# A change to a kernel

A Trainium2 kernel in raw Bass. Each change is traced through the code before it is run; then its result is given, and at the end why.

## The inputs

From the reference program:

~~~python
kernel_name = 'mk_gnn_resnorm_d4_gnn_r8_2cb5a8'
~~~

The reference program's inputs, by name, type and shape:

~~~text
x: float32 [6250, 128]
src: int32 [206250]
dst: int32 [206250]
edge_attr_64: float32 [206250, 64]
edge_type_3: int32 [206250]
edge_weight: float32 [206250]
node_type_3: int32 [6250]
L0_gnn_W_e: float32 [3, 128, 128]
L0_gnn_b_e: float32 [3, 128]
L0_gnn_W_n: float32 [3, 128, 512]
L0_gnn_b_n: float32 [3, 128]
L1_gnn_weight: float32 [128, 128]
L1_gnn_bias: float32 [128]
L3_gnn_weight: float32 [128, 128]
L3_gnn_weight_edge: float32 [64, 128]
L3_gnn_bias: float32 [128]
~~~

## The kernel

This version passes the check below. Parts that the changes do not touch are left out, as marked.

~~~python
from contextlib import ExitStack
import concourse.bass as bass
from concourse import mybir
F32 = mybir.dt.float32
I32 = mybir.dt.int32
I16 = mybir.dt.int16
BF16 = mybir.dt.bfloat16
ALU = mybir.AluOpType
ACT = mybir.ActivationFunctionType
AX = mybir.AxisListType
P = 128
N, E, D, T, FE = 6250, 206250, 128, 3, 64
NB = -(-N // P)
NFULL = N // P
NREST = N - NFULL * P
NP = NB * P
NO_NODE = NP
EC = E // P
# ... lines 19 to 29 stand in the diff
SSTEPS = C // (SU * SQ)
assert SSTEPS * SU * SQ == C
KEY, DST, WGT, SRCF, SLOC, POS2, IDX0 = range(7)
NF = 7
KT = 8192
assert KT > NP + P
R_DLOC, R_WGT, R_SRCF, R_SLOC, R_POS2 = range(5)
# ... lines 37 to 44 stand in the diff
def at_least(eng, sem, value):
    if not isinstance(value, int) or value > 0:
        eng.wait_ge(sem, value)
def in_steps(eng, n, body):
# ... lines 49 to 54 stand in the diff
        ctx.enter_context(nc.allow_non_contiguous_dma(reason="node types, leftover edges"))
        def sb(name, cols, dt=F32, rows=P):
            return ctx.enter_context(nc.sbuf_tensor(name, [rows, cols], dt))
        def sem(name):
            return ctx.enter_context(nc.semaphore(name))
        def sems(name, n):
            return [sem(f"{name}{i}") for i in range(n)]
        edge_fields = nc.dram_tensor("edge_fields", (EPAD, NF), F32, kind="Internal").ap()
        edge_feats = nc.dram_tensor("edge_feats", (EPAD, FE), F32, kind="Internal").ap()
        sorted_msgs = nc.dram_tensor("sorted_msgs", (P, TP * MW), F32, kind="Internal").ap()
        typed_msgs = nc.dram_tensor("typed_msgs", (NP, T * D), F32, kind="Internal").ap()
        table2 = nc.dram_tensor("table2", (NP, D), F32, kind="Internal").ap()
        table3 = nc.dram_tensor("table3", (NP, D), F32, kind="Internal").ap()
        X = sb("X", NB * D)
        X3 = X[:, :].rearrange("p (b f) -> p b f", b=NB)
        ident = sb("ident", P)
        before = sb("before", P)
        ones = sb("ones", P)
# ... lines 73 to 87 left out
        bucket_of = [sb(f"bucket_of{i}", NG, I32, rows=1) for i in range(2)]
        start_of = sb("start_of", NG, I32, rows=1)
        node0 = sb("node0", NG)
        is_sorted = sb("is_sorted", 2, I32, rows=1)
        R = sb("R", TP * NR)
        R3 = R[:, :].rearrange("p (t r) -> p t r", r=NR)
# ... lines 94 to 102 left out
        ps = [ctx.enter_context(nc.psum_tensor(f"ps{i}", [P, 512], F32)) for i in range(8)]
# ... lines 104 to 106 left out
        for _ in range(4):
# ... lines 108 to 113 left out
        buckets = []
        for _ in range(2):
# ... lines 116 to 119 left out
        for _ in range(2):
# ... lines 121 to 123 left out
        for _ in range(2):
# ... lines 125 to 128 left out
        sfeat, _ = cut(C * NF, SQ * SU * FE)
        sfeat4 = sfeat.rearrange("p (q u r) -> p q u r", q=SQ, u=SU)
        sfield, _ = cut(C * NF + SQ * SU * FE, SQ * SU * NF)
        sfield4 = sfield.rearrange("p (q u r) -> p q u r", q=SQ, u=SU)
        sidx, _ = cut(C * NF + SQ * SU * (FE + NF), SQ * SU)
# ... lines 134 to 140 left out
        iota_g = room(NG)
        past = room(NG)
# ... lines 143 to 147 left out
        e0f = room(NG)
        Tb = [small[:, i * NB:(i + 1) * NB] for i in range(2)]
        groups_i = small[:, 2 * NB:3 * NB].bitcast(I32)
# ... lines 151 to 156 left out
        endcol = small[:, 11 * NB:11 * NB + 4]
        viol = small[:, 12 * NB:12 * NB + 4]
# ... lines 159 to 165 left out
        s_v1 = sem("s_v1")
# ... lines 167 to 171 left out
        s_pastp = sem("s_pastp")
        s_viol = sem("s_viol")
        s_violp = sem("s_violp")
# ... lines 175 to 183 left out
        with nc.Block() as block:
# ... lines 185 to 208 left out
            def _(pool):
# ... lines 210 to 217 left out
                pool.affine_select(out=ident[:, :], in_=ident[:, :], compare_op=ALU.not_equal, fill=1.0,
                                   base=0, pattern=[[-1, P]], channel_multiplier=1).then_inc(s_cst, 1)
                pool.affine_select(out=before[:, :], in_=before[:, :], compare_op=ALU.is_gt, fill=0.0,
                                   base=0, pattern=[[1, P]], channel_multiplier=-1).then_inc(s_cst, 1)
# ... lines 222 to 258 left out
            def _(pe):
                pe.wait_ge(s_w, 16 * 9)
                pe.wait_ge(s_cst, 7)
                for t in range(T):
                    pe.transpose(ps[0][:, t * D:(t + 1) * D], wenat[:, t, :], ident[:, :]).then_inc(s_wT, 1)
                for c in range(T + 1):
                    for t in range(T):
                        pe.transpose(ps[1 + c][:, t * D:(t + 1) * D], wnat[:, t, c * D:(c + 1) * D],
                                     ident[:, :]).then_inc(s_wT, 1)
                pe.transpose(ps[5][:, 0:FE], w3es[:, :], ident[0:FE, 0:FE]).then_inc(s_wT, 1)
                pe.wait_ge(s_wTe, T + 3)
                pe.matmul(ps[6][0:FE, 0:D], w3eT[:, :], w3s[:, :], start=True, stop=True).then_inc(s_wT, 1)
                pe.wait_ge(s_wTe, T + 4)
                def pair(i, n=2):
                    for k in range(n):
                        pe.wait_ge(s_xs, i * 2 + (k + 1))
                        pe.transpose(ps[k][:, 0:P], xsts[k], ident[:, :]).then_inc(s_xT, 1)
                    for k in range(n):
# ... lines 277 to 279 left out
                        pe.matmul(ps[6 + k][:, 0:T * D], ones[0:1, :], be_row[:, :], start=False, stop=True).then_inc(s_m, 1)
                in_steps(pe, NB // 2, pair)
                pair(NB // 2, 1)
                for k in range(2):
                    pe.wait_ge(s_tot, k + 1)
                    pe.matmul(ps[2 + k][:, 0:NB], before[:, :], Tb[k], start=True, stop=True).then_inc(s_pref, 1)
                    pe.matmul(ps[2 + k][:, 64:64 + NB], ones[:, :], Tb[k], start=True, stop=True).then_inc(s_pref, 1)
                    pe.wait_ge(s_end, k + 1)
# ... lines 288 to 297 stand in the diff
                    n[0] += 1
                    ins.then_inc(s_v1, 1)
                    return n[0]
                def link(ins):
                    dve.wait_ge(s_v1, do(ins))
                return n, do, link
            def place(dve, do, link, bkt, base):
                link(dve.memset(pos, float(OUTSIDE)))
                masked, scanned, picked = {}, {}, {}
                for b in range(NB + 2):
                    if b < NB:
                        if b >= 2:
                            dve.wait_ge(s_v1, picked[b - 2])
                        masked[b] = do(dve.tensor_scalar(masks[b % 2], bkt, float(b), None, ALU.is_equal))
                    if 1 <= b <= NB:
                        dve.wait_ge(s_v1, masked[b - 1])
                        scanned[b - 1] = do(dve.tensor_tensor_scan(scans[(b - 1) % 2], masks[(b - 1) % 2], masks[(b - 1) % 2],
                                                                   base[:, b - 1:b], ALU.add, ALU.bypass))
                        dve.wait_ge(s_v1, scanned[b - 1])
                        picked[b - 1] = do(dve.copy_predicated(pos, masks[(b - 1) % 2], scans[(b - 1) % 2]))
                dve.wait_ge(s_v1, picked[NB - 1])
            steps_done = [0]
            @block.vector
            def _(dve):
                n, do, link = count_on(dve)
# ... lines 323 to 333 left out
                dve.memset(f3[:, :, POS2:POS2 + 1], float(OUTSIDE)).then_inc(s_fillf, 1)
# ... lines 335 to 356 left out
                for k, bkt in enumerate((dbkt, sbkt)):
                    tot, end, base = Tb[k], ends[k], bases[k]
                    last = [0, 0]
                    for b in range(NB):
                        at_least(dve, s_v1, last[b % 2])
                        last[b % 2] = do(dve.tensor_scalar(masks[b % 2], bkt, float(b), 0.0, ALU.is_equal, ALU.add,
                                                           accum_out=tot[:, b:b + 1]))
                    dve.wait_ge(s_v1, n[0])
                    dve.sem_inc(s_tot, 1)
                    dve.wait_ge(s_pref, 2 * k + 2)
# ... lines 367 to 373 stand in the diff
                    if k:
                        link(dve.scalar_tensor_tensor(base, starts, float(GE), ps[2 + k][:, 0:NB], ALU.mult, ALU.add))
                    else:
                        link(dve.tensor_copy(viol[:, 2:3], total[:, 0:1]))
                        link(dve.tensor_copy(groups_f, total))
                        link(dve.tensor_tensor_scan(base, groups_f, groups_f, 0.0, ALU.add, ALU.bypass))
                        link(dve.tensor_tensor(base, base, groups_f, ALU.subtract))
                        link(dve.scalar_tensor_tensor(ahead, starts, -float(GE), base, ALU.mult, ALU.add))
                        link(dve.memset(steps_[:, NB - 1:NB], 0.0))
                        link(dve.tensor_tensor(steps_[:, 0:NB - 1], ahead[:, 1:NB], ahead[:, 0:NB - 1], ALU.subtract))
                        link(dve.tensor_tensor(base, base, ps[2 + k][:, 0:NB], ALU.add))
                    dve.sem_inc(s_end, 1)
                    dve.wait_ge(s_endT, 2 * k + 2)
                    do(dve.tensor_copy(endcol[0:NB, k:k + 1], ps[4][0:NB, 0:1]))
# ... lines 388 to 402 stand in the diff
                link(dve.tensor_scalar(u_i, t_i, P - 1, None, ALU.bitwise_and))
                link(dve.tensor_scalar(t_i, t_i, 7, None, ALU.logical_shift_right))
                link(dve.tensor_copy(pos, u_i))
# ... lines 406 to 412 stand in the diff
        s_fields = sem("s_fields")
        s_sfeat = sems("s_sfeat", SQ)
        s_sextra = sem("s_sextra")
        s_sfield = sems("s_sfield", SQ)
        s_srow = sems("s_srow", SQ)
        attr_main = attr[0:MAIN, :].rearrange("(p c) f -> p (c f)", p=P)
        with nc.Block() as block:
            @block.sync
            def _(sp):
                given = sp.value_load(is_sorted[0:1, 0:1], min_val=0, max_val=1)
                with sp.If(given == 1):
                    sp.dma_start(edge_fields[0:MAIN, :].rearrange("(p c) r -> p (c r)", p=P),
                                 Fc[:, 0:EC * NF]).then_inc(s_fields, 16)
                    sp.dma_start(edge_fields[MAIN:E, :], F3[0:EREST, EC, :]).then_inc(s_fields, 16)
                    sp.wait_ge(s_fields, 32)
                with sp.If(given == 0):
                    def step(i, last=False):
                        for h in range(SQ):
                            at_least(sp, s_srow[h], i * (2 * 16 * SU))
                            n = SU - 1 if last and h == SQ - 1 else SU
                            sp.dma_start(sfeat4[:, h, 0:n, :],
                                         attr_main[:, bass.ds(i * (SQ * SU * FE) + h * (SU * FE), n * FE)]
                                         .rearrange("p (u f) -> p u f", u=n)).then_inc(s_sfeat[h], 16)
# ... lines 436 to 440 left out
                    sp.dma_start(sfeat4[0:EREST, SQ - 1, SU - 1, :], attr[MAIN:E, :]).then_inc(s_sextra, 16)
            @block.vector
            def _(dve):
                given = dve.value_load(is_sorted[0:1, 0:1], min_val=0, max_val=1)
                with dve.If(given == 0):
                    n, do, link = count_on(dve, steps_done[0])
# ... lines 447 to 450 left out
                    def step(i):
                        for h in range(SQ):
                            at_least(dve, s_srow[h], i * (2 * 16 * SU))
                            dve.tensor_copy(sfield4[:, h, :, :], F3[:, bass.ds(i * (SQ * SU) + h * SU, SU), :]).then_inc(s_sfield[h], 1)
                            dve.tensor_copy(sidx3[:, h, :], pos.bitcast(I32)[:, bass.ds(i * (SQ * SU) + h * SU, SU)]).then_inc(s_sfield[h], 1)
                    in_steps(dve, SSTEPS, step)
            @block.gpsimd
            def _(pool):
                given = pool.value_load(is_sorted[0:1, 0:1], min_val=0, max_val=1)
                with pool.If(given == 0):
                    beyond = pool.to_reg(E - 1)
                    def step(i, last=False):
                        for h in range(SQ):
                            pool.wait_ge(s_sfeat[h], i * 16 + 16)
                            pool.wait_ge(s_sfield[h], i * 2 + 2)
                            if last and h == SQ - 1:
                                pool.wait_ge(s_sextra, 16)
                            pool.sem_inc(s_turn, 1)
                            for u in range(SU):
                                for table, ring in ((edge_feats, sfeat4), (edge_fields, sfield4)):
                                    pool.indirect_dma_start(
                                        out=table, out_offset=bass.IndirectOffsetOnAxis(ap=sidx3[:, h, u:u + 1], axis=0),
                                        in_=ring[:, h, u, :], in_offset=None,
                                        bounds_check=beyond, oob_is_err=False).then_inc(s_srow[h], 16)
# ... lines 475 to 480 left out
        acc, at = cut(0, NB * T * P)
        fld4, at = cut4(at, NF)
        fld4i = fld4.bitcast(I32)
        rel, at = cut(at, Q * U)
        rel3 = rel.rearrange("p (q u) -> p q u", q=Q)
        got4, at = cut4(at, D)
# ... lines 487 to 525 stand in the diff
                given = sp.value_load(is_sorted[0:1, 0:1], min_val=0, max_val=1)
                sp.dma_start(edge_feats[0:MAIN, :].rearrange("(p c) f -> p (c f)", p=P), attr_main,
# ... lines 528 to 565 stand in the diff
                dve.memset(fill2, 0.0).then_inc(s_fill2, 1)
                dve.wait_ge(s_fill2, 1)
# ... lines 568 to 599 stand in the diff
            return v.unsqueeze(2).to_broadcast([P, NB, D])
        def wide(v):
            return v.rearrange("p (b f) -> p b f", b=NB)
        def sum_of_squares(dve, link, h3, sq3, to):
            link(dve.tensor_tensor(sq3, h3, h3, ALU.mult))
            link(dve.tensor_reduce(out=to, in_=sq3, axis=AX.X, op=ALU.add))
# ... lines 606 to 623 left out
            def link(self, ins):
                self.n += 1
                ins.then_inc(self.v, 1)
                self.dve.wait_ge(self.v, self.n)
# ... lines 628 to 634 left out
        h4, sq4, S = (cut(i * NB * D, NB * D)[0] for i in range(3))
# ... lines 636 to 642 left out
        S = cut(NB * D, NB * D)[0]
# ... lines 644 to 693 left out
        with nc.Block() as block:
# ... lines 695 to 767 left out
            def _(act):
                for k, f, i, o, kw in chain.jobs:
                    act.wait_ge(chain.ask, k)
                    act.activation(o, i, f, **kw).then_inc(chain.did, 1)
                    if k == 1:
                        act.wait_ge(s_x1, 1)
                        def bucket(b):
                            at_least(act, s_xT5, b)
                            act.copy(xst4, X[:, bass.ds(b * D, D)]).then_inc(s_xs5, 1)
                            act.wait_ge(s_xT5, b + 1)
                            act.copy(xTs4, ps[0][:, 0:P]).then_inc(s_xTe5, 1)
                            act.wait_ge(s_o5, b + 1)
                            act.copy(S[:, bass.ds(b * D, D)], ps[1][:, 0:D]).then_inc(s_S5, 1)
                        in_steps(act, NB, bucket)
            @block.tensor
            def _(pe):
                def bucket(b):
                    at_least(pe, s_S5, b)
                    pe.wait_ge(s_xs5, b + 1)
                    pe.transpose(ps[0][:, 0:P], xst4, ident[:, :]).then_inc(s_xT5, 1)
                    pe.wait_ge(s_xTe5, b + 1)
                    pe.matmul(ps[1][:, 0:D], xTs4, w1s[:, :], start=True, stop=True).then_inc(s_o5, 1)
                in_steps(pe, NB, bucket)
        kept4, at = cut4(2 * NB * D, NR)
        hotw4, at = cut4(at, P)
        hotT4, at = cut4(at, P)
        msg4, at = cut4(at, MW)
        mrow, at = cut(at, Q * U)
# ... lines 796 to 886 stand in the diff
        hot74, at = cut4(at, P)
        s_zero7 = sem("s_zero7")
        s_rec7 = sems("s_rec7", Q)
        iota_u = iota[:, 0:P].unsqueeze(1).to_broadcast([P, U, P])
        def hot_of(col):
            return col.unsqueeze(2).to_broadcast([P, U, P])
# ... lines 893 to 926 stand in the diff
        sq83, h83 = wide(sq8), wide(h8)
        agg7 = acc7.rearrange("p (b f) -> p b f", b=NB)
# ... lines 929 to 932 left out
        with nc.Block() as block:
# ... lines 934 to 964 left out
            def _(sp):
                sp.wait_ge(s_y8, 1)
                sp.dma_start(table2.rearrange("(b p) f -> p b f", p=P), wide(y)).then_inc(s_st8, 16)
                sp.wait_ge(s_st8, 16)
        AW9 = D + 1
        acc9, at = cut(0, NB * AW9)
        got94, at = cut4(at, AW9)
        hot94, at = cut4(at, P)
        gidx, at = cut(at, Q * U)
# ... lines 974 to 1025 stand in the diff
        s_x3 = sem("s_x3")
        with nc.Block() as block:
            @block.vector
# ... lines 1029 to 1045 left out
            def _(sp):
                sp.wait_ge(s_x3, 1)
                sp.dma_start(table3.rearrange("(b p) f -> p b f", p=P), X3).then_inc(s_st10, 16)
                sp.wait_ge(s_st10, 16)
        accN, at = cut(0, NB * P)
        accE, at = cut(at, NB * P)
        got114, at = cut4(at, D)
        hot114, at = cut4(at, P)
        feat4, at = cut4(at, FE)
        gidx, at = cut(at, Q * U)
        gidx3 = gidx.bitcast(I32).rearrange("p (q u) -> p q u", q=Q)
        s_zero11 = sem("s_zero11")
        s_feat11 = sems("s_feat11", Q)
        with nc.Block() as block:
            @block.sync
# ... lines 1061 to 1101 stand in the diff
        n_st = cut(4 * NB * P, P)[0]
        e_st = cut(4 * NB * P + P, P)[0]
        s_st12 = sem("s_st12")
# ... lines 1105 to 1162 left out
~~~

## The check

Each version is built for the chip and then run in the instruction-level simulator with its race detector on. The run must end, and the outputs must be finite and agree with the reference within bounds. A version can fail by a data race, a semaphore race, a deadlock, NaN or inf, wrong values, a read of memory that it has not written, or a refusal by the build. The simulator fills memory that was never written with NaN and refuses most reads of bytes that still belong to an earlier tile.

## Change 1, to the kernel above

~~~diff
--- before.py
+++ after.py
@@ -19,11 +19,13 @@
 MAIN = EC * P
 EREST = E - MAIN
 C = EC + 1
-U, Q = 4, 4
+U, Q = 2, 8
 GE = U * P
 NG = -(-((E + NB * (GE - 1)) // GE) // Q) * Q
 TP = NG * U
 STEPS = NG // Q
+HG = NG // 2
+assert HG <= 512 and GE & (GE - 1) == 0
 EPAD = E + GE
 OUTSIDE = 1 << 22
 SU, SQ = 13, 4
@@ -37,8 +39,6 @@
 NR = 5
 MONE, MLOC = D, D + 1
 MW = D + 2
-FILL = 16
-assert TP % FILL == 0 and TP // FILL == STEPS
 EPS = 1e-5
 MIN_NORM = 1e-15
 MAX_NORM = 1.0 - 0.004
@@ -49,6 +49,10 @@
     body(0)
     with eng.Fori(1, n, 1) as i:
         body(i)
+def in_groups(eng, step):
+    step(0)
+    with eng.Fori(Q, NG - Q + 1, Q) as g0:
+        step(g0)
 def build(nc, x, src, dst, attr, etype, weight, ntype, w_e, b_e, w_n, b_n, w1, b1, w3, w3e, b3, out):
     ctx = ExitStack()
     with ctx:
@@ -288,10 +292,13 @@
                     pe.transpose(ps[4][0:NB, 0:P], ends[k], ident[:, :]).then_inc(s_endT, 1)
                     pe.transpose(ps[4][0:NB, P:2 * P], steps_, ident[:, :]).then_inc(s_endT, 1)
                     pe.wait_ge(s_past, k + 1)
-                    pe.matmul(ps[5][:, 0:NG], ones[0:NB, :], past[0:NB, :], start=True, stop=True).then_inc(s_pastp, 1)
-                    pe.matmul(ps[2 + k][0:1, 0:NG], endcol[0:NB, 2:3], past[0:NB, :], start=True, stop=True).then_inc(s_pastp, 1)
+                    for j in range(2):
+                        half = past[0:NB, j * HG:(j + 1) * HG]
+                        pe.matmul(ps[4 + j][:, 0:HG], ones[0:NB, :], half, start=True, stop=True).then_inc(s_pastp, 1)
+                        if not k:
+                            pe.matmul(ps[2 + j][0:1, 0:HG], endcol[0:NB, 2:3], half, start=True, stop=True).then_inc(s_pastp, 1)
                 pe.wait_ge(s_viol, 1)
-                pe.matmul(ps[4][0:1, 0:1], viol[:, 0:1], ones[:, 0:1], start=True, stop=True).then_inc(s_violp, 1)
+                pe.matmul(ps[3][0:1, 0:1], viol[:, 0:1], ones[:, 0:1], start=True, stop=True).then_inc(s_violp, 1)
             def count_on(dve, start=0):
                 n = [start]
                 def do(ins):
@@ -367,7 +374,7 @@
                     total = ps[2 + k][:, 64:64 + NB]
                     link(dve.tensor_scalar(groups_f, total, float(GE - 1), None, ALU.add))
                     link(dve.tensor_copy(groups_i, groups_f))
-                    link(dve.tensor_scalar(groups_i, groups_i, 9, None, ALU.logical_shift_right))
+                    link(dve.tensor_scalar(groups_i, groups_i, GE.bit_length() - 1, None, ALU.logical_shift_right))
                     link(dve.tensor_copy(groups_f, groups_i))
                     link(dve.tensor_tensor_scan(end, groups_f, groups_f, 0.0, ALU.add, ALU.bypass))
                     link(dve.tensor_tensor(starts, end, groups_f, ALU.subtract))
@@ -388,15 +395,16 @@
                     link(dve.tensor_copy(endcol[0:NB, 2:3], ps[4][0:NB, P:P + 1]))
                     link(dve.tensor_scalar(past[0:NB, :], iota_g[0:NB, :], endcol[0:NB, k:k + 1], None, ALU.is_ge))
                     dve.sem_inc(s_past, 1)
-                    dve.wait_ge(s_pastp, 2 * k + 2)
-                    do(dve.tensor_scalar(bucket_of[k][:, :], ps[5][0:1, 0:NG], float(NB - 1), None, ALU.min))
-                    if not k:
-                        do(dve.tensor_scalar(node0[:, :], ps[5][:, 0:NG], float(NB - 1), float(P), ALU.min, ALU.mult))
-                        link(dve.scalar_tensor_tensor(e0f[0:1, :], iota_g[0:1, :], float(GE), ps[2][0:1, 0:NG],
-                                                      ALU.mult, ALU.add))
-                        link(dve.tensor_scalar(start_of[:, :], e0f[0:1, :], float(E), None, ALU.min))
-                    else:
-                        dve.wait_ge(s_v1, n[0])
+                    dve.wait_ge(s_pastp, 4 + 2 * k)
+                    for j in range(2):
+                        half = slice(j * HG, (j + 1) * HG)
+                        do(dve.tensor_scalar(bucket_of[k][:, half], ps[4 + j][0:1, 0:HG], float(NB - 1), None, ALU.min))
+                        if not k:
+                            do(dve.tensor_scalar(node0[:, half], ps[4 + j][:, 0:HG], float(NB - 1), float(P), ALU.min, ALU.mult))
+                            link(dve.scalar_tensor_tensor(e0f[0:1, half], iota_g[0:1, half], float(GE), ps[2 + j][0:1, 0:HG],
+                                                          ALU.mult, ALU.add))
+                            link(dve.tensor_scalar(start_of[:, half], e0f[0:1, half], float(E), None, ALU.min))
+                    dve.wait_ge(s_v1, n[0])
                 place(dve, do, link, sbkt, bases[1])
                 t_i, u_i = tmp.bitcast(I32), scans[1].bitcast(I32)
                 link(dve.tensor_scalar(t_i, pos, -1.0, None, ALU.add))
@@ -406,7 +414,7 @@
                 link(dve.tensor_copy(scans[1], t_i))
                 link(dve.scalar_tensor_tensor(F3[:, :, POS2], pos, float(TP), scans[1], ALU.mult, ALU.add))
                 dve.wait_ge(s_violp, 1)
-                link(dve.tensor_scalar(is_sorted[:, 0:1], ps[4][0:1, 0:1], 0.0, None, ALU.is_equal))
+                link(dve.tensor_scalar(is_sorted[:, 0:1], ps[3][0:1, 0:1], 0.0, None, ALU.is_equal))
                 steps_done[0] = n[0]
         s_turn = sem("s_turn")
         s_placed = sem("s_placed")
@@ -487,39 +495,53 @@
         hot4, at = cut4(at, T * P)
         FILL2 = 8
         fill2, at = cut(at, FILL2 * MW)
-        s_hot = sems("s_hot", Q)
-        s_mm = sems("s_mm", Q)
-        s_acc = sems("s_acc", Q)
+        s_hot = sem("s_hot")
+        s_mm = sem("s_mm")
+        s_acc = sem("s_acc")
+        s_kept = sem("s_kept")
+        s_rel = sem("s_rel")
         s_fld = sems("s_fld", Q)
-        s_kept = sems("s_kept", Q)
         s_got = sems("s_got", Q)
-        s_rel = sems("s_rel", Q)
         s_zero = sem("s_zero")
         s_fill2 = sem("s_fill2")
         s_fills2 = sem("s_fills2")
         s_feats = sem("s_feats")
         s_feats2 = sem("s_feats2")
         typed_rows = typed_msgs.rearrange("n (t f) -> (n t) f", t=T)
-        def sums_up(dve, k, h, i, acc_at, part_of, base):
-            b = dve.value_load(bucket_of[k][0:1, bass.ds(i * Q + h, 1)], min_val=0, max_val=NB - 1)
-            dve.wait_ge(s_mm[h], i + (1 + base))
-            at_least(dve, s_acc[h - 1] if h else s_acc[Q - 1], i + (1 + base) if h else i + base)
-            last = None
-            for a, part in zip(acc_at(b), part_of(h)):
-                last = dve.tensor_tensor(a, part, a, ALU.add)
-            last.then_inc(s_acc[h], 1)
-        LAG = 2
-        def hot_then_add(dve, one_hot, add):
-            def step(i):
+        def arrived(g0, per=16, base=0):
+            return g0 * (per // Q) + (per + base * STEPS * per)
+        def slot_free(eng, done, g, base=0):
+            at_least(eng, done, g + (1 - Q + base))
+        def buckets_at(engine, table, first, n):
+            _, values = nc.values_load_multi_w_load_instructions(table[0:1, bass.ds(first, n)], engines=(engine,),
+                                                                 min_val=0, max_val=NB - 1)
+            return values
+        LAG = Q // 2
+        def two_steps(eng, engine, table, first, second):
+            def step(g0):
+                peeled = isinstance(g0, int)
+                buckets = None
+                if table is not None:
+                    buckets = buckets_at(engine, table, 0 if peeled else g0 - LAG, LAG if peeled else Q)
+                    if peeled:
+                        buckets = [None] * LAG + list(buckets)
                 for h in range(Q):
-                    one_hot(i, h)
-                    if h >= LAG:
-                        add(i, h - LAG)
-                    elif not isinstance(i, int) or i > 0:
-                        add(i - 1, h + Q - LAG)
-            in_steps(dve, STEPS, step)
-            for h in range(Q - LAG, Q):
-                add(STEPS - 1, h)
+                    first(g0 + h, g0, h)
+                    if h >= LAG or not peeled:
+                        second(g0 + (h - LAG), (h - LAG) % Q, buckets[h] if buckets else None)
+            in_groups(eng, step)
+            buckets = buckets_at(engine, table, NG - LAG, LAG) if table is not None else [None] * LAG
+            for h in range(LAG):
+                second(NG - LAG + h, Q - LAG + h, buckets[h])
+        def hot_then_add(dve, table, one_hot, parts, base):
+            def add(g, h, b):
+                dve.wait_ge(s_mm, g + (1 + base))
+                at_least(dve, s_acc, g + base)
+                last = None
+                for a, part in parts(b, h):
+                    last = dve.tensor_tensor(a, part, a, ALU.add)
+                last.then_inc(s_acc, 1)
+            two_steps(dve, mybir.EngineType.DVE, table, one_hot, add)
         with nc.Block() as block:
             @block.sync
             def _(sp):
@@ -528,38 +550,38 @@
                              cond=given).then_inc(s_feats, 16)
                 sp.dma_start(edge_feats[MAIN:E, :], attr[MAIN:E, :], cond=given).then_inc(s_feats2, 16)
                 sp.wait_ge(s_fill2, 2)
-                def step(i):
+                def step(g0):
                     for h in range(Q):
-                        e0 = sp.value_load(start_of[0:1, bass.ds(i * Q + h, 1)], min_val=0, max_val=E)
-                        at_least(sp, s_mm[h], i)
-                        at_least(sp, s_kept[h], i)
+                        e0 = sp.value_load(start_of[0:1, bass.ds(g0 + h, 1)], min_val=0, max_val=E)
+                        slot_free(sp, s_mm, g0 + h)
+                        slot_free(sp, s_kept, g0 + h)
                         sp.dma_start(fld4[:, h, :, :], edge_fields[bass.ds(e0, GE), :]
                                      .rearrange("(p u) r -> p u r", u=U)).then_inc(s_fld[h], 16)
                     for k in range(2):
-                        sp.dma_start(sorted_msgs[:, bass.ds(i * (2 * FILL2 * MW) + k * FILL2 * MW, FILL2 * MW)],
+                        sp.dma_start(sorted_msgs[:, bass.ds(g0 * (U * MW) + k * FILL2 * MW, FILL2 * MW)],
                                      fill2).then_inc(s_fills2, 16)
-                in_steps(sp, STEPS, step)
+                in_groups(sp, step)
                 sp.wait_ge(s_fills2, 32 * STEPS)
             @block.gpsimd
             def _(pool):
-                def step(i):
+                def step(g0):
                     for h in range(Q):
-                        pool.wait_ge(s_fld[h], i * 16 + 16)
-                        at_least(pool, s_mm[h], i)
+                        pool.wait_ge(s_fld[h], arrived(g0))
+                        slot_free(pool, s_mm, g0 + h)
                         pool.sem_inc(s_turn, 1)
                         for u in range(U):
                             pool.indirect_dma_start(
                                 out=got4[:, h, u, :], out_offset=None, in_=typed_rows,
                                 in_offset=bass.IndirectOffsetOnAxis(ap=fld4i[:, h, u, IDX0:IDX0 + 1], axis=0)
                             ).then_inc(s_got[h], 16)
-                in_steps(pool, STEPS, step)
+                in_groups(pool, step)
             @block.scalar
             def _(act):
-                def step(i):
+                def step(g0):
                     for h in range(Q):
-                        act.wait_ge(s_fld[h], i * 16 + 16)
-                        act.copy(R3[:, bass.ds(i * (Q * U) + h * U, U), R_WGT:NR], fld4[:, h, :, WGT:POS2 + 1]).then_inc(s_kept[h], 1)
-                in_steps(act, STEPS, step)
+                        act.wait_ge(s_fld[h], arrived(g0))
+                        act.copy(R3[:, bass.ds(g0 * U + h * U, U), R_WGT:NR], fld4[:, h, :, WGT:POS2 + 1]).then_inc(s_kept, 1)
+                in_groups(act, step)
             @block.vector
             def _(dve):
                 f2 = fill2.rearrange("p (u r) -> p u r", u=FILL2)
@@ -568,32 +590,31 @@
                 dve.memset(f2[:, :, MLOC:MLOC + 1], -1.0).then_inc(s_fill2, 1)
                 dve.memset(acc, 0.0).then_inc(s_zero, 1)
                 dve.wait_ge(s_zero, 1)
-                def one_hot(i, h):
-                    dve.wait_ge(s_fld[h], i * 16 + 16)
-                    at_least(dve, s_mm[h], i)
-                    first = node0[:, bass.ds(i * Q + h, 1)]
-                    dve.tensor_scalar(R3[:, bass.ds(i * (Q * U) + h * U, U), R_DLOC], fld4[:, h, :, DST], first, None, ALU.subtract)
-                    dve.tensor_scalar(rel3[:, h, :], fld4[:, h, :, KEY], first, None, ALU.subtract).then_inc(s_rel[h], 1)
-                    dve.wait_ge(s_rel[h], i + 1)
+                def one_hot(g, g0, h):
+                    dve.wait_ge(s_fld[h], arrived(g0))
+                    slot_free(dve, s_mm, g)
+                    first = node0[:, bass.ds(g, 1)]
+                    dve.tensor_scalar(rel3[:, h, :], fld4[:, h, :, KEY], first, None, ALU.subtract).then_inc(s_rel, 1)
+                    dve.tensor_scalar(R3[:, bass.ds(g0 * U + h * U, U), R_DLOC], fld4[:, h, :, DST], first, None, ALU.subtract)
+                    dve.wait_ge(s_rel, g + 1)
                     for u in range(U):
                         last = dve.tensor_scalar(hot4[:, h, u, :], iota[:, :], rel3[:, h, u:u + 1], None, ALU.is_equal)
-                    last.then_inc(s_hot[h], 1)
-                def add(i, h):
-                    sums_up(dve, 0, h, i, lambda b: [acc[:, bass.ds(b * (T * P), T * P)]],
-                            lambda h: [ps[h][:, 0:T * P]], 0)
-                hot_then_add(dve, one_hot, add)
+                    last.then_inc(s_hot, 1)
+                def parts(b, h):
+                    return [(acc[:, bass.ds(b * (T * P), T * P)], ps[h][:, 0:T * P])]
+                hot_then_add(dve, bucket_of[0], one_hot, parts, 0)
             @block.tensor
             def _(pe):
-                def step(i):
+                def step(g0):
                     for h in range(Q):
-                        pe.wait_ge(s_hot[h], i + 1)
-                        pe.wait_ge(s_got[h], i * (16 * U) + 16 * U)
-                        at_least(pe, s_acc[h], i)
+                        pe.wait_ge(s_hot, g0 + (h + 1))
+                        pe.wait_ge(s_got[h], arrived(g0, 16 * U))
+                        slot_free(pe, s_acc, g0 + h)
                         for u in range(U):
                             last = pe.matmul(ps[h][:, 0:T * P], got4[:, h, u, :], hot4[:, h, u, :],
                                              start=(u == 0), stop=(u == U - 1))
-                        last.then_inc(s_mm[h], 1)
-                in_steps(pe, STEPS, step)
+                        last.then_inc(s_mm, 1)
+                in_groups(pe, step)
         def sm(i):
             return small[:, i * NB:(i + 1) * NB]
         def along(v):
@@ -796,91 +817,84 @@
         mrow3 = mrow.rearrange("p (q u) -> p q u", q=Q)
         midx, at = cut(at, Q * U)
         midx3 = midx.bitcast(I32).rearrange("p (q u) -> p q u", q=Q)
-        s_one6 = sem("s_one6")
-        s_keep6 = sems("s_keep6", Q)
-        s_hot6 = sems("s_hot6", Q)
-        s_fld6 = sems("s_fld6", Q)
-        s_T6 = sems("s_T6", Q)
-        s_Te6 = sems("s_Te6", Q)
-        s_G6 = sems("s_G6", Q)
-        s_Ge6 = sems("s_Ge6", Q)
-        s_row6 = sems("s_row6", Q)
+        s_ones5 = sem("s_ones5")
+        s_keep_w = sem("s_keep_w")
+        s_hot_w = sem("s_hot_w")
+        s_fld_w = sem("s_fld_w")
+        s_turned = sem("s_turned")
+        s_turnedc = sem("s_turnedc")
+        s_msg = sem("s_msg")
+        s_msgc = sem("s_msgc")
+        s_row_w = sems("s_row_w", Q)
         msg_rows = sorted_msgs.rearrange("p (t r) -> (p t) r", r=MW)
+        def row_written(eng, g0, h):
+            at_least(eng, s_row_w[h], g0 * (16 * U // Q))
         with nc.Block() as block:
             @block.vector
             def _(dve):
-                dve.memset(msg4[:, :, :, MONE], 1.0).then_inc(s_one6, 1)
-                def step(i):
+                dve.memset(msg4[:, :, :, MONE], 1.0).then_inc(s_ones5, 1)
+                def step(g0):
                     for h in range(Q):
-                        at_least(dve, s_T6[h], i)
-                        at_least(dve, s_row6[h], i * (16 * U))
-                        dve.tensor_copy(kept4[:, h, :, :], R3[:, bass.ds(i * (Q * U) + h * U, U), :]).then_inc(s_keep6[h], 1)
-                        dve.wait_ge(s_keep6[h], i * 2 + 1)
+                        slot_free(dve, s_turned, g0 + h)
+                        row_written(dve, g0, h)
+                        dve.tensor_copy(kept4[:, h, :, :], R3[:, bass.ds(g0 * U + h * U, U), :]).then_inc(s_keep_w, 1)
+                        dve.wait_ge(s_keep_w, g0 * 2 + (2 * h + 1))
                         dve.tensor_scalar(mrow3[:, h, :], kept4[:, h, :, R_DLOC], P - 0.5, float(OUTSIDE),
-                                          ALU.is_gt, ALU.mult).then_inc(s_keep6[h], 1)
+                                          ALU.is_gt, ALU.mult).then_inc(s_keep_w, 1)
                         for u in range(U):
                             last = dve.tensor_scalar(hotw4[:, h, u, :], iota[:, 0:P], kept4[:, h, u, R_DLOC:R_DLOC + 1],
                                                      kept4[:, h, u, R_WGT:R_WGT + 1], ALU.is_equal, ALU.mult)
-                        last.then_inc(s_hot6[h], 1)
-                        dve.wait_ge(s_keep6[h], i * 2 + 2)
+                        last.then_inc(s_hot_w, 1)
+                        dve.wait_ge(s_keep_w, g0 * 2 + (2 * h + 2))
                         dve.tensor_tensor(midx3[:, h, :], mrow3[:, h, :], kept4[:, h, :, R_POS2], ALU.add)
-                        dve.tensor_copy(msg4[:, h, :, MLOC], kept4[:, h, :, R_SLOC]).then_inc(s_fld6[h], 1)
-                in_steps(dve, STEPS, step)
-            def turn_then_take(eng, turn, take):
-                def step(i):
-                    for h in range(Q):
-                        turn(i, h)
-                        if h:
-                            take(i, h - 1)
-                        elif not isinstance(i, int) or i > 0:
-                            take(i - 1, Q - 1)
-                in_steps(eng, STEPS, step)
-                take(STEPS - 1, Q - 1)
+                        dve.tensor_copy(msg4[:, h, :, MLOC], kept4[:, h, :, R_SLOC]).then_inc(s_fld_w, 1)
+                in_groups(dve, step)
+            def turned_part(h):
+                return ps[h][:, 0:U * P]
+            def message_part(h):
+                return ps[h][:, U * P:U * P + U * D]
             @block.tensor
             def _(pe):
-                def turn(i, h):
-                    pe.wait_ge(s_hot6[h], i + 1)
-                    at_least(pe, s_Te6[h], i)
+                def turn(g, g0, h):
+                    pe.wait_ge(s_hot_w, g + 1)
+                    slot_free(pe, s_msgc, g)
                     for u in range(U):
-                        last = pe.transpose(ps[h][:, u * P:(u + 1) * P], hotw4[:, h, u, :], ident[:, :])
-                    last.then_inc(s_T6[h], 1)
-                def take(i, h):
-                    b = pe.value_load(bucket_of[0][0:1, bass.ds(i * Q + h, 1)], min_val=0, max_val=NB - 1)
-                    pe.wait_ge(s_Te6[h], i + 1)
-                    at_least(pe, s_Ge6[h], i)
+                        last = pe.transpose(turned_part(h)[:, u * P:(u + 1) * P], hotw4[:, h, u, :], ident[:, :])
+                    last.then_inc(s_turned, 1)
+                def take(g, h, b):
+                    pe.wait_ge(s_turnedc, g + 1)
                     for u in range(U):
-                        last = pe.matmul(ps[4 + h][:, u * D:(u + 1) * D], hotT4[:, h, u, :],
+                        last = pe.matmul(message_part(h)[:, u * D:(u + 1) * D], hotT4[:, h, u, :],
                                          S[:, bass.ds(b * D, D)], start=True, stop=True)
-                    last.then_inc(s_G6[h], 1)
-                turn_then_take(pe, turn, take)
+                    last.then_inc(s_msg, 1)
+                two_steps(pe, mybir.EngineType.PE, bucket_of[0], turn, take)
             @block.scalar
             def _(act):
-                def turned(i, h):
-                    act.wait_ge(s_T6[h], i + 1)
-                    at_least(act, s_G6[h], i)
-                    act.copy(hotT4[:, h, :, :], ps[h][:, :].rearrange("p (u f) -> p u f", u=U)).then_inc(s_Te6[h], 1)
-                def taken(i, h):
-                    act.wait_ge(s_G6[h], i + 1)
-                    at_least(act, s_row6[h], i * (16 * U))
-                    act.copy(msg4[:, h, :, 0:D], ps[4 + h][:, :].rearrange("p (u f) -> p u f", u=U)).then_inc(s_Ge6[h], 1)
-                turn_then_take(act, turned, taken)
+                def turned(g, g0, h):
+                    act.wait_ge(s_turned, g + 1)
+                    slot_free(act, s_msg, g)
+                    act.copy(hotT4[:, h, :, :], turned_part(h).rearrange("p (u f) -> p u f", u=U)).then_inc(s_turnedc, 1)
+                def taken(g, h, b):
+                    act.wait_ge(s_msg, g + 1)
+                    act.wait_ge(s_fld_w, g + 1)
+                    act.copy(msg4[:, h, :, 0:D], message_part(h).rearrange("p (u f) -> p u f", u=U)).then_inc(s_msgc, 1)
+                two_steps(act, None, None, turned, taken)
             @block.gpsimd
             def _(pool):
                 beyond = pool.to_reg(P * TP - 1)
-                pool.wait_ge(s_one6, 1)
-                def step(i):
+                pool.wait_ge(s_ones5, 1)
+                def step(g0):
                     for h in range(Q):
-                        pool.wait_ge(s_Ge6[h], i + 1)
-                        pool.wait_ge(s_fld6[h], i + 1)
+                        pool.wait_ge(s_msgc, g0 + (h + 1))
                         pool.sem_inc(s_turn, 1)
                         for u in range(U):
                             pool.indirect_dma_start(
                                 out=msg_rows, out_offset=bass.IndirectOffsetOnAxis(ap=midx3[:, h, u:u + 1], axis=0),
                                 in_=msg4[:, h, u, :], in_offset=None,
-                                bounds_check=beyond, oob_is_err=False).then_inc(s_row6[h], 16)
-                in_steps(pool, STEPS, step)
+                                bounds_check=beyond, oob_is_err=False).then_inc(s_row_w[h], 16)
+                in_groups(pool, step)
                 for h in range(Q):
-                    pool.wait_ge(s_row6[h], STEPS * 16 * U)
+                    pool.wait_ge(s_row_w[h], STEPS * 16 * U)
         AW = D + 1
         acc7, at = cut(0, NB * AW)
         rec74, at = cut4(at, MW)
@@ -893,34 +907,34 @@
         with nc.Block() as block:
             @block.sync
             def _(sp):
-                def step(i):
+                def step(g0):
                     for h in range(Q):
-                        at_least(sp, s_mm[h], i + STEPS)
-                        sp.dma_start(rec74[:, h, :, :], sorted_msgs[:, bass.ds(i * (Q * U * MW) + h * (U * MW), U * MW)]
+                        slot_free(sp, s_mm, g0 + h, NG)
+                        sp.dma_start(rec74[:, h, :, :], sorted_msgs[:, bass.ds(g0 * (U * MW) + h * (U * MW), U * MW)]
                                      .rearrange("p (u r) -> p u r", u=U)).then_inc(s_rec7[h], 16)
-                in_steps(sp, STEPS, step)
+                in_groups(sp, step)
             @block.vector
             def _(dve):
                 dve.memset(acc7, 0.0).then_inc(s_zero7, 1)
                 dve.wait_ge(s_zero7, 1)
-                def one_hot(i, h):
-                    dve.wait_ge(s_rec7[h], i * 16 + 16)
-                    at_least(dve, s_mm[h], i + STEPS)
-                    dve.tensor_tensor(hot74[:, h, :, :], iota_u, hot_of(rec74[:, h, :, MLOC]), ALU.is_equal).then_inc(s_hot[h], 1)
-                def add(i, h):
-                    sums_up(dve, 1, h, i, lambda b: [acc7[:, bass.ds(b * AW, AW)]], lambda h: [ps[h][:, 0:AW]], STEPS)
-                hot_then_add(dve, one_hot, add)
+                def one_hot(g, g0, h):
+                    dve.wait_ge(s_rec7[h], arrived(g0))
+                    slot_free(dve, s_mm, g, NG)
+                    dve.tensor_tensor(hot74[:, h, :, :], iota_u, hot_of(rec74[:, h, :, MLOC]), ALU.is_equal).then_inc(s_hot, 1)
+                def parts(b, h):
+                    return [(acc7[:, bass.ds(b * AW, AW)], ps[h][:, 0:AW])]
+                hot_then_add(dve, bucket_of[1], one_hot, parts, NG)
             @block.tensor
             def _(pe):
-                def step(i):
+                def step(g0):
                     for h in range(Q):
-                        pe.wait_ge(s_hot[h], i + (1 + STEPS))
-                        at_least(pe, s_acc[h], i + STEPS)
+                        pe.wait_ge(s_hot, g0 + (h + 1 + NG))
+                        slot_free(pe, s_acc, g0 + h, NG)
                         for u in range(U):
                             last = pe.matmul(ps[h][:, 0:AW], hot74[:, h, u, :], rec74[:, h, u, 0:AW],
                                              start=(u == 0), stop=(u == U - 1))
-                        last.then_inc(s_mm[h], 1)
-                in_steps(pe, STEPS, step)
+                        last.then_inc(s_mm, 1)
+                in_groups(pe, step)
         top = big_words - 2 * NB * D
         sq8 = cut(top, NB * D)[0]
         h8 = cut(top + NB * D, NB * D)[0]
@@ -974,52 +988,51 @@
         gidx3 = gidx.bitcast(I32).rearrange("p (q u) -> p q u", q=Q)
         assert at <= top
         s_zero9 = sem("s_zero9")
-        s_idx = sems("s_idx", Q)
-        def gather_step(pool, table, to, base):
-            def step(i):
+        s_idx = sem("s_idx")
+        def gather_rows(pool, table, to, k):
+            def step(g0):
                 for h in range(Q):
-                    pool.wait_ge(s_idx[h], i + (1 + base))
-                    at_least(pool, s_mm[h], i + (2 * STEPS + base))
+                    pool.wait_ge(s_idx, g0 + (h + 1 + k * NG))
+                    slot_free(pool, s_mm, g0 + h, (2 + k) * NG)
                     pool.sem_inc(s_turn, 1)
                     for u in range(U):
                         pool.indirect_dma_start(
                             out=to[:, h, u, 0:D], out_offset=None, in_=table,
                             in_offset=bass.IndirectOffsetOnAxis(ap=gidx3[:, h, u:u + 1], axis=0)
                         ).then_inc(s_got[h], 16)
-            return step
-        def index_and_hot(dve, hot, base):
-            def one_hot(i, h):
-                at_least(dve, s_mm[h], i + (2 * STEPS + base))
-                dve.tensor_copy(gidx3[:, h, :], R3[:, bass.ds(i * (Q * U) + h * U, U), R_SRCF]).then_inc(s_idx[h], 1)
-                dve.tensor_tensor(hot[:, h, :, :], iota_u, hot_of(R3[:, bass.ds(i * (Q * U) + h * U, U), R_DLOC]),
-                                  ALU.is_equal).then_inc(s_hot[h], 1)
+            in_groups(pool, step)
+        def index_and_hot(dve, hot, k):
+            def one_hot(g, g0, h):
+                slot_free(dve, s_mm, g, (2 + k) * NG)
+                rows = bass.ds(g0 * U + h * U, U)
+                dve.tensor_copy(gidx3[:, h, :], R3[:, rows, R_SRCF]).then_inc(s_idx, 1)
+                dve.tensor_tensor(hot[:, h, :, :], iota_u, hot_of(R3[:, rows, R_DLOC]), ALU.is_equal).then_inc(s_hot, 1)
             return one_hot
         with nc.Block() as block:
             @block.gpsimd
             def _(pool):
                 pool.wait_ge(s_zero9, 2)
-                in_steps(pool, STEPS, gather_step(pool, table2, got94, 0))
+                gather_rows(pool, table2, got94, 0)
             @block.vector
             def _(dve):
+                dve.memset(got94[:, :, :, D], 1.0).then_inc(s_zero9, 1)
                 dve.memset(acc9, 0.0).then_inc(s_zero9, 1)
-                dve.memset(got94[:, :, :, D], 1.0).then_inc(s_zero9, 1)
                 dve.wait_ge(s_zero9, 2)
-                def add(i, h):
-                    sums_up(dve, 0, h, i, lambda b: [acc9[:, bass.ds(b * AW9, AW9)]], lambda h: [ps[h][:, 0:AW9]],
-                            2 * STEPS)
-                hot_then_add(dve, index_and_hot(dve, hot94, 0), add)
+                def parts(b, h):
+                    return [(acc9[:, bass.ds(b * AW9, AW9)], ps[h][:, 0:AW9])]
+                hot_then_add(dve, bucket_of[0], index_and_hot(dve, hot94, 0), parts, 2 * NG)
             @block.tensor
             def _(pe):
-                def step(i):
+                def step(g0):
                     for h in range(Q):
-                        pe.wait_ge(s_hot[h], i + (1 + 2 * STEPS))
-                        pe.wait_ge(s_got[h], i * (16 * U) + 16 * U * (1 + STEPS))
-                        at_least(pe, s_acc[h], i + 2 * STEPS)
+                        pe.wait_ge(s_hot, g0 + (h + 1 + 2 * NG))
+                        pe.wait_ge(s_got[h], arrived(g0, 16 * U, 1))
+                        slot_free(pe, s_acc, g0 + h, 2 * NG)
                         for u in range(U):
                             last = pe.matmul(ps[h][:, 0:AW9], hot94[:, h, u, :], got94[:, h, u, :],
                                              start=(u == 0), stop=(u == U - 1))
-                        last.then_inc(s_mm[h], 1)
-                in_steps(pe, STEPS, step)
+                        last.then_inc(s_mm, 1)
+                in_groups(pe, step)
         agg9 = acc9.rearrange("p (b f) -> p b f", b=NB)
         degn = small[:, 13 * NB:14 * NB]
         s_st10 = sem("s_st10")
@@ -1061,41 +1074,41 @@
             def _(sp):
                 sp.wait_ge(s_feats, 16)
                 sp.wait_ge(s_feats2, 16)
-                def step(i):
+                def step(g0):
                     for h in range(Q):
-                        e0 = sp.value_load(start_of[0:1, bass.ds(i * Q + h, 1)], min_val=0, max_val=E)
-                        at_least(sp, s_mm[h], i + 3 * STEPS)
+                        e0 = sp.value_load(start_of[0:1, bass.ds(g0 + h, 1)], min_val=0, max_val=E)
+                        slot_free(sp, s_mm, g0 + h, 3 * NG)
                         sp.dma_start(feat4[:, h, :, :], edge_feats[bass.ds(e0, GE), :]
                                      .rearrange("(p u) r -> p u r", u=U)).then_inc(s_feat11[h], 16)
-                in_steps(sp, STEPS, step)
+                in_groups(sp, step)
             @block.gpsimd
             def _(pool):
-                in_steps(pool, STEPS, gather_step(pool, table3, got114, STEPS))
+                gather_rows(pool, table3, got114, 1)
             @block.vector
             def _(dve):
                 dve.memset(accN, 0.0).then_inc(s_zero11, 1)
                 dve.memset(accE[0:FE, :], 0.0).then_inc(s_zero11, 1)
                 dve.wait_ge(s_zero11, 2)
-                def add(i, h):
-                    sums_up(dve, 0, h, i, lambda b: [accN[:, bass.ds(b * P, P)], accE[0:FE, bass.ds(b * P, P)]],
-                            lambda h: [ps[h][:, 0:P], ps[h][0:FE, P:2 * P]], 3 * STEPS)
-                hot_then_add(dve, index_and_hot(dve, hot114, STEPS), add)
+                def parts(b, h):
+                    return [(accN[:, bass.ds(b * P, P)], ps[h][:, 0:P]),
+                            (accE[0:FE, bass.ds(b * P, P)], ps[h][0:FE, P:2 * P])]
+                hot_then_add(dve, bucket_of[0], index_and_hot(dve, hot114, 1), parts, 3 * NG)
             @block.tensor
             def _(pe):
-                def step(i):
+                def step(g0):
                     for h in range(Q):
-                        pe.wait_ge(s_hot[h], i + (1 + 3 * STEPS))
-                        pe.wait_ge(s_feat11[h], i * 16 + 16)
-                        at_least(pe, s_acc[h], i + 3 * STEPS)
+                        pe.wait_ge(s_hot, g0 + (h + 1 + 3 * NG))
+                        pe.wait_ge(s_feat11[h], arrived(g0))
+                        slot_free(pe, s_acc, g0 + h, 3 * NG)
                         for u in range(U):
                             pe.matmul(ps[h][0:FE, P:2 * P], feat4[:, h, u, :], hot114[:, h, u, :],
                                       start=(u == 0), stop=(u == U - 1))
-                        pe.wait_ge(s_got[h], i * (16 * U) + 16 * U * (1 + 2 * STEPS))
+                        pe.wait_ge(s_got[h], arrived(g0, 16 * U, 2))
                         for u in range(U):
                             last = pe.matmul(ps[h][:, 0:P], got114[:, h, u, :], hot114[:, h, u, :],
                                              start=(u == 0), stop=(u == U - 1))
-                        last.then_inc(s_mm[h], 1)
-                in_steps(pe, STEPS, step)
+                        last.then_inc(s_mm, 1)
+                in_groups(pe, step)
         h12 = cut(2 * NB * P, NB * D)[0]
         sq12 = cut(3 * NB * P, NB * D)[0]
         h123, sq123 = wide(h12), wide(sq12)
~~~

### Trace

1. Hunks in order.
   - Constants: `U, Q = 2, 8`; `HG` added, `FILL` and its assert removed.
   - `in_groups` added.
   - PE prefix part: two halves into `ps[4+j]` and `ps[2+j]`; the violation sum moves to `ps[3]`.
   - DVE: shift amount from `GE`; halves read back; `is_sorted` from `ps[3]`.
   - Typed-message phase: `s_hot`, `s_mm`, `s_acc`, `s_kept`, `s_rel` become single; `two_steps` and `buckets_at` added; R_DLOC and `rel3` writes swapped.
   - Message phase: new semaphores; `turned_part` and `message_part` share bank `ps[h]`.
   - Sorted sum, table2 gather and table3 phases: rebased on `NG`; two memsets swapped.

2. Sizes. NB = 49 and GE = 256. 206250 + 49·255 = 218745, whose floor over 256 is 854, so NG = 856, TP = 1712, STEPS = 107, HG = 428. The halves cover 856 columns, and 428 fp32 fit one 2 KiB bank, the limit the Trainium skill's PSUM page gives for one matmul. `GE.bit_length() - 1` = 8, and 2^8 = 256. The largest `POS2` for a real slot is 127·1712 + 1711 = 219135, which is P·TP − 1 and exact in fp32.

3. Loops. `in_groups` runs step(0), then g0 = 8, 16, ..., 848 under stop 849. That is 1 + 106 = 107 trips, the last covering groups 848 to 855. The fill writes at `g0 * (U * MW)`: 16 tiles per trip, 107·16 = 1712 = TP, and the final wait is 32·107. The removed assert (TP/16 equal to STEPS) still holds. Any use of `FILL` in an omitted line is not visible.

4. Could the PSUM moves in the sort part collide? For k=0, PE writes `ps[4]`, `ps[2]`, `ps[5]`, `ps[3]` after `s_past` 1.
   - DVE's earlier reads of `ps[4]` (endcol) and `ps[2]` (total, base) are complete, because each `link` waits for the count including the preceding `do`.
   - `ps[3]` last held weight transposes, whose evacuation PE awaited with `T + 4` = 7.
   - `s_pastp` rises by 4, and DVE waits 4. For k=1 it rises by 2 and DVE waits 6.
   - DVE ends k=0 with `dve.wait_ge(s_v1, n[0])` before `s_tot` 2 lets PE write `ps[3]` again.

5. The violation matmul may run while DVE reads `ps[4]` and `ps[5]` for `bucket_of[1]`. It writes `ps[3]`. DVE's k=1 reads of `ps[3]` were linked before `s_end` 2, which precedes `s_past` 2. No same-bank overlap remains. The dropped k=1 row in `ps[3]` had no reader.

6. Wait arithmetic. `arrived(g0)` is 2·g0 + 16: 16 at g0=0, 32 at 8, 1712 at 848. With per=32 it is 4·g0 + 32, plus 107·32 per earlier phase. `slot_free` asks g − 7 + base: g=7 asks nothing, g=8 asks 1, g=855 asks 848. Later bases are NG, 2NG and 3NG; PE and DVE each add exactly NG to `s_mm`, `s_hot` and `s_acc` per phase. `s_idx` uses k·NG, also right.

7. Could one semaphore for all slots be met by the wrong increment? Each merged one has a single incrementing engine. The Trainium skill states that matmuls complete in program order and that the ACT and DVE queues are strict FIFO, so value g+1 means group g. DMA counts, which can finish out of order, keep one semaphore per slot (`s_fld[h]`, `s_got[h]`, `s_row_w[h]`, `s_rec7[h]`, `s_feat11[h]`), and slot reuse waits for consumers that already took the full count.

8. `two_steps`. First trip: h=4..7 take groups 0..3 with values 0..3. Trip g0=8 loads buckets 4..11; h=0 takes group 4, slot (0−4)%8 = 4; h=7 takes 11, slot 3. Tail: groups 852..855, slots 4..7. Indices agree. In `add`, `at_least(dve, s_acc, g + base)` orders each accumulator read after the previous write, which matters because DRAIN alone does not make that safe.

9. The swapped writes. The `R3` R_DLOC write carries no increment and reads `fld4`. Can SP overwrite `fld4` first? SP waits `s_mm`; that matmul waited `s_hot`, raised by a later DVE instruction of the same FIFO. ACT's `R_WGT:NR` columns are disjoint, and its read is covered by `s_kept`. Readers of R_DLOC are in later blocks. `rel3` is read after `s_rel` g+1. That closes.

10. Message phase, bank h. `turn(g)` writes columns 0..255 after `s_msgc` ≥ g−7, so ACT's message read of g−8 is over. ACT reads the turned half after `s_turned` g+1; PE writes columns 256..511 only after `s_turnedc` g+1; ACT reads them after `s_msg` g+1. PE and ACT alternate on the bank. `start=True` clears bits, not data, and nothing accumulates across instructions here.

11. Removed waits there. ACT no longer waits for the row DMA before writing `msg4`; it waits `s_fld_w` g+1, raised after DVE's `row_written`, which for g0=8 asks 32, both DMAs of group g−8. Pool dropped its own field wait; `s_msgc` g+1 follows ACT's `s_fld_w` wait, so `midx3` and MLOC are written. `s_keep_w` asks 2g+1 and 2g+2: 17 and 18 for group 8. `hotT4` reuse is held by `s_msg` ≥ g−7, and `hotw4` by `s_turned`.

12. Deadlock? PE turn(8) needs taken(0). ACT does that after turned(4), needing turn(4) and take(0), both earlier in PE order. In the summing phases DVE's one_hot(g) needs matmul g−8, while PE at g needs add g−8; DVE has finished adds through g−5 before it. No cycle.

13. Later phases. The table3 phase runs two complete accumulation groups in turn in bank h, so the second start harms no partial sum. The swapped `got94` and `acc9` memsets both precede the wait for 2. Padded reads at e0 = E end at E + 256 = EPAD. The fill of the pad rows is in omitted lines.

14. Space. Persistent growth: four NG-wide arrays, 4·404·4 = 6464 B, less 96·5·4 = 1920 B in `R`, net 4544 B. Q·U stays 16, so ring cuts keep their size. `iota_g`, `past` and `e0f` grow 1616 B each in scratch whose bounds are omitted; the total cannot be formed. Semaphores fall in number. `buckets_at` holds eight registers per trip; no printed limit is exceeded.

15. Nothing traced reaches a fault. The riskiest new access is the shared message bank, closed by `slot_free(pe, s_msgc, g)` and `pe.wait_ge(s_turnedc, g + 1)`. Remaining risk is a build refusal over space or registers. The forecast is a pass.

Verdict before the run: it passes the check (chance of passing: 77 in 100).

### Result

The version passed the check.

## Why change 1 passed

A near version failed with a data race:

~~~text
PsumBankConflict: PSUM bank conflict (core 0): DVE READ(ps4) and the earlier PE WRITE(ps4) both use PSUM bank 4, partitions 0-31, and nothing orders them: the earlier instruction is PE instruction #179 and engine DVE is only synchronized with PE instructions through #178.
Prior Instruction I-292 :  PE Matmult wait:S[s_viol]>=1 out=[dt.float32@ps4_set:[[512, 1], [1, 1]]] in=[dt.float32@ones_set:[[128, 128], [1, 1]], dt.float32@small_set+588:[[980, 128], [1, 1]]] start_tensor_calc=True stop_tensor_calc=True tile_size=(128, 32) tile_position=(0, 0)  update:S[s_violp]++1
[cut]
~~~

From that version to this one:

~~~diff
--- before.py
+++ after.py
@@ -299,5 +299,5 @@
                             pe.matmul(ps[2 + j][0:1, 0:HG], endcol[0:NB, 2:3], half, start=True, stop=True).then_inc(s_pastp, 1)
                 pe.wait_ge(s_viol, 1)
-                pe.matmul(ps[4][0:1, 0:1], viol[:, 0:1], ones[:, 0:1], start=True, stop=True).then_inc(s_violp, 1)
+                pe.matmul(ps[3][0:1, 0:1], viol[:, 0:1], ones[:, 0:1], start=True, stop=True).then_inc(s_violp, 1)
             def count_on(dve, start=0):
                 n = [start]
@@ -415,5 +415,5 @@
                 link(dve.scalar_tensor_tensor(F3[:, :, POS2], pos, float(TP), scans[1], ALU.mult, ALU.add))
                 dve.wait_ge(s_violp, 1)
-                link(dve.tensor_scalar(is_sorted[:, 0:1], ps[4][0:1, 0:1], 0.0, None, ALU.is_equal))
+                link(dve.tensor_scalar(is_sorted[:, 0:1], ps[3][0:1, 0:1], 0.0, None, ALU.is_equal))
                 steps_done[0] = n[0]
         s_turn = sem("s_turn")
~~~

For `k = 1` PE writes the two halves of the group map into `ps[4 + j]`. DVE waits `s_pastp` 6 (4 from the first pass, 2 from the second) and reads both banks into `bucket_of[1]`. PE's next instruction is the violation sum, gated only by `pe.wait_ge(s_viol, 1)`. Nothing tells PE that these DVE reads are over.

The near version sent that sum to `ps[4]`. Its message names the matmul waiting on `s_viol`, PE #179, and says DVE is synchronized only through #178. The DVE reader is likely the `bucket_of[1]` read for `j = 0`, as the message prints only `READ(ps4)`.

Here the sum goes to `ps[3][0:1, 0:1]`, and `is_sorted` reads it there. DVE's last printed reads of `ps[3]`, `total` and the `base` update, are linked before `s_end` 2. PE waits for that and then `s_past` 2 before the sum, and for `k = 1` the row matmul is skipped by `if not k:`. DVE's own read follows `s_violp`.

The rule comes from the message and the Trainium skill's PSUM page: engines sharing a bank and quadrant must be ordered. The merged counters hold because each has one incrementing engine and DMA counts stay per slot.

On a chip. No chip run of this version is shown, and a pass in the simulator leaves that open.

The trace in hindsight. The forecast was right. Step 5 decided it: it asked whether the violation matmul may run beside DVE's reads of `ps[4]` and `ps[5]`, and closed it with the bank, `ps[3]`, and with `s_end` 2 before `s_past` 2. The recounts hold: NG 856, 107 trips, `POS2` limit 219135, net growth 4544 B. Step 4's claim that the weight transposes in `ps[3]` were evacuated rests on left-out DVE or ACT lines. Steps 13 and 14 left the pad-row fill, the scratch bounds and the register count open; the pass settles that the build accepts the space and registers, and that the simulator met no unwritten read in this run.

To carry over. When a result is split over more PSUM banks, check each later matmul into one of those banks for a wait that covers the other engine's new reads. A semaphore raised for its inputs need not cover them.
